# A change to a kernel

A Trainium2 kernel in raw Bass. Each change is traced through the code before it is run; then its result is given, and at the end why.

## The kernel

This version passes the check below. Parts that the changes do not touch are left out, as marked.

~~~python
import math
from contextlib import ExitStack
import numpy as np
import concourse.bass as bass
import concourse.mybir as mybir
F32 = mybir.dt.float32
F32R = mybir.dt.float32r
ALU = mybir.AluOpType
ACT = mybir.ActivationFunctionType
AX = mybir.AxisListType
C, H, W = 64, 56, 56
HW = H * W
G, CPG = 8, 8
EPS = 1e-5
NCH = 7
NX = 4
CH = HW // NCH
EARLY = 8
SPLIT_AT = 12
FOLD_AT = 24
FIRST = (slice(0, CH), slice(CH, 3 * CH), slice(3 * CH, HW))
NT = 25
HALF_KEYS = 24
PAIR = 2 * NT - 1
QC = 392
SC = 448
CT = HW // SC
NP = 3
SPARE = 1.6
GROUPS = [range(a, b) for a, b in ((0, 4), (4, 8), (8, 12), (12, 16), (16, 19), (19, 22), (22, 25))]
LAST_GROUPS = GROUPS[:-1] + [range(22, 24), range(24, 25)]
BATCHES = [range(0, 7), range(7, 13), range(13, 19), range(19, 25)]
RING = 10
HALF = 1536
POOL_OF = (2, 2, 2, 2, 2, 1, 0)
POOLED = [t for g, (r, m) in enumerate(zip(GROUPS, POOL_OF)) for t in (r[:m] if g else r[1:1 + m])]
POOLED_IN = 5
LAT = 60
HALO_LAST = (3, 4, 5, 6, 7, 8, 0, 1, 2)
LAST_ORDER = (3, 0, 2, 1)
TOP, CR = 16, 6
Z_MID = (HW * math.exp(1 / HW) + HW + math.e - 1) / 2
SUM = -1
def base(n):
    return PAIR * (n // 2) + (NT - 1) * (n % 2)
def keys_of(n, t):
    return t if n % 2 == 0 else t - 1 if t else HALF_KEYS
def tiles_of(s):
    p, r = divmod(s, PAIR)
    return ([(2 * p, r)] if r < NT else []) + ([(2 * p + 1, r - NT + 1)] if r >= NT - 1 else [])
def groups(n, n_img):
    return LAST_GROUPS if n == n_img - 1 else GROUPS
def group_of(t):
    return next(g for g, r in enumerate(GROUPS) if t in r)
def piece(m):
    s, c = divmod(m, NP)
    cuts = ((0, 3, 6, 7), (0, 2, 5, 7), (0, 1, 4, 7))[s % 3]
    k, bank = divmod(CT * s + cuts[c], 3)
    return s, cuts[c], cuts[c + 1], k, bank
def chunks(k, total):
    return [divmod(i, CT) for i in range(3 * k, min(3 * k + 3, CT * total))]
def copies(k, total):
    s, j = divmod(min(3 * k + 3, CT * total) - 1, CT)
    return next(m for m in range(NP * s, NP * s + NP) if piece(m)[1] <= j < piece(m)[2]) + 1
def scored(s):
    return (CT * s + 2) // 3
def group_of(t):
    return next(g for g, r in enumerate(GROUPS) if t in r)
def batch_of(t):
    return next(b for b, r in enumerate(BATCHES) if t in r)
class Fill:
    def __init__(self, kind, n, i, j, first, last, n_img):
        self.kind, self.n, self.i, self.j, self.first, self.last = kind, n, i, j, first, last
        tiles = BATCHES[i] if kind == "g" else groups(n, n_img)[i] if kind == "o" else GROUPS[i]
        width = {"g": 1, "o": 2, "z": 4}[kind]
        tiles = [t for t in tiles if kind != "z" or t not in POOLED]
        if kind == "z" and i == POOLED_IN:
            tiles.append(SUM)
        self.units = [[(t, h) for h in range(width)] for t in tiles]
def plan(n_img):
    total = PAIR * n_img // 2
    n_buf = scored(total)
    pre, main = [], []
    for n in range(n_img):
        for b, r in enumerate(BATCHES):
            f = base(n) - NT + 6 + 4 * b
            pre.append(Fill("g", n, b, 0, f if n else b // 2, f + 4 if n else b // 2 + 1, n_img))
        for g, r in enumerate(groups(n, n_img)):
            o = [Fill("o", n, g, p, base(n) + r[-1], 0, n_img) for p in range(4)]
            z = [Fill("z", n, g, i, base(n) + GROUPS[g][-1], 0, n_img) for i in range(2)] if g < len(GROUPS) else []
            main += o + z
    adds = [(n, t, h) for n in range(n_img) for t in POOLED for h in range(2)]
    conv = [(n, step) for n in range(n_img - 1) for step in range(20)]
    inf = float("inf")
    fills, ended, cleared = [], {}, {}
# ... lines 96 to 98 left out
    tp = ta = td = tg = 0.0
# ... lines 100 to 102 left out
    def units_at(f, after):
        t, h = f.units[after][0]
        return end_add.get((f.n, POOLED[-1], f.j), inf) + LAT if t == SUM else 0.0
    while n_a < 2 * total or main or cur is not None or n_ev < len(fills) or adds or conv:
# ... lines 107 to 128 left out
        best_p = min(t_s, t_op)
# ... lines 130 to 176 left out
            elif n_a % 2:
                end_a[n_a // 2 + 1] = ta
            else:
                end_p2[n_a // 2 - 1] = ta
            n_a += 1
        elif best_p == now:
            kind = "S" if t_s <= t_op else fills[cur].kind if cur is not None else pick[0].kind
            turn = 0 if cols[kind] == mode else 200 if kind == "S" else 140
            mode = cols[kind]
            if kind == "S":
                tp = t_s + sum(200 * len(tiles_of(s)) for s, _ in chunks(n_s, total)) + turn
                end_s[n_s] = tp + 160
                pe.append(("S", n_s, 0))
# ... lines 190 to 239 left out
def layer0(nc, ctx, memory, a, x, yd, hld, n_img):
    def sb(name, shape, dt=F32):
        return memory.enter_context(nc.sbuf_tensor("l0_" + name, shape, dt))
    def sem(name):
        return ctx.enter_context(nc.semaphore("l0_" + name))
    X2 = [sb(f"X2{i}", [128, HW]) for i in range(NX)]
    XH = [sb(f"XH{i}", [128, CH], F32R) for i in range(2)]
    XX = [sb(f"XX{i}", [128, CH], F32R) for i in range(4)]
    P2 = [sb(f"P2{i}", [128, 2, CH]) for i in range(3)]
    XB = [sb(f"XB{i}", [128, 4, CH]) for i in range(3)]
    U = [sb(f"U{i}", [128, 4, CH]) for i in range(3)]
    self_ = sb("self", [128, 3, 128])
    sel = sb("sel", [128, 3, 128], F32R)
    R = sb("R", [128, 32])
    vec = sb("vec", [128, 3])
    Mm = sb("Mm", [128, 128])
    W3 = sb("W3", [128, 2, 128])
    W2 = sb("W2", [128, 2, 128])
    W1 = sb("W1", [128, 2, 128])
    WT = sb("WT", [128, 2, 128])
# ... lines 260 to 263 left out
    YO = [sb(f"YO{i}", [128, HW]) for i in range(2)]
    TH = sb("TH", [128, HW // 4])
    HO = [sb(f"HO{i}", [128, HW // 4], F32R) for i in range(2)]
    LO = [sb(f"LO{i}", [128, HW // 4], F32R) for i in range(2)]
    SEL = memory.enter_context(nc.psum_tensor("l0_SEL", [128, 2, 2, 512], F32))
    TY = [memory.enter_context(nc.psum_tensor(f"l0_TY{i}", [128, 512], F32)) for i in range(4)]
# ... lines 270 to 273 left out
    s_mm = sem("mm")
# ... lines 275 to 287 left out
    p_y = sem("py")
    a_s = sem("as")
# ... lines 290 to 292 left out
    v_t = sem("vt")
    NU = NCH * n_img
    def t_use(u, j):
        return 4 * u + j + max(0, u - 1)
    def y_use(u):
        return 4 * min(u + 2, NU) + u
    def cols(u):
        return slice((u % NCH) * CH, (u % NCH + 1) * CH)
    def stored(e):
        for n in range(max(0, n_img - 2), n_img):
            e.wait_ge(s_st[n % 2], 64 * (n // 2 + 1))
            e.wait_ge(s_hl[n % 2], 128 * (n // 2 + 1))
    def read(e):
        e.wait_ge(a_s, 3 * NU)
        e.wait_ge(v_t, y_use(NU - 1) + 1)
    def sync(e, early, small):
        def load(n):
            if n >= NX:
                e.wait_ge(g_x, NCH * (n - NX + 1))
            for b in range(4):
                c = 32 * (b // 2)
                e.dma_start(X2[n % NX][32 * b:32 * b + 32, :], x[n, c:c + 32]).then_inc(s_ld[n % NX], 16)
        def load_first(part):
            w = FIRST[part]
            for b in range(4):
                c = 32 * (b // 2)
                e.dma_start(X2[0][32 * b:32 * b + 32, w], x[0, c:c + 32, w]).then_inc(s_l0[part] if part < 2 else s_ld[0], 16)
        def split_out(n):
            e.wait_ge(g_h, 2 * n + 2)
            for part, t in enumerate((HO[n % 2], LO[n % 2])):
                for j in range(4):
                    w = slice(HW // 4 * j, HW // 4 * (j + 1))
                    e.dma_start(hld[n, part, :, w], t[32 * j:32 * j + 32, :].bitcast(F32)).then_inc(s_hl[n % 2], 16)
        load_first(0)
        for k in range(2):
            e.dma_start(be3[64 * k:64 * k + 64, :, :].rearrange("p m c -> p (m c)"),
                        a["be3"][k].partition_broadcast(64)).then_inc(s_w3, 16)
        e.dma_start(W3[:, :, :], a["W3"]).then_inc(s_w3, 16)
        e.dma_start(W2[:, :, :], a["W2"]).then_inc(s_w2, 16)
        load_first(1)
        for dst, src in ((bias[:, :], a["bias"]), (R[:, :], a["R"])):
            e.dma_start(dst, src).then_inc(s_b, 16)
        load_first(2)
        small()
        for n in range(1, min(NX, n_img)):
            load(n)
        for n in range(n_img):
            e.wait_ge(v_t, y_use(NCH * n + NCH - 1) + 1)
            if n >= 1:
                e.wait_ge(g_h, 2 * n)
            for j in range(4):
                w = slice(HW // 4 * j, HW // 4 * (j + 1))
                for m in range(2):
                    e.dma_start(TH[32 * j + 16 * m:32 * j + 16 * m + 16, :], YO[n % 2][32 * m:32 * m + 16, w])\
                     .then_inc(s_th, 16)
            for m in range(4):
                e.dma_start(yd[n, 16 * m:16 * m + 16], YO[n % 2][32 * m:32 * m + 16, :]).then_inc(s_st[n % 2], 16)
            if n + NX < n_img:
                load(n + NX)
            if n >= 1:
                split_out(n - 1)
            if EARLY <= n < EARLY + 2 * len(early) and (n - EARLY) % 2 == 0:
                for i in range(2):
                    e.wait_ge(s_st[i], 64)
                    e.wait_ge(s_hl[i], 128)
                early[(n - EARLY) // 2]()
        split_out(n_img - 1)
        stored(e)
    def gpsimd(e):
        def masked(u):
            n = u // NCH
            if u in (0, 1):
                e.wait_ge(s_l0[u], 64)
            elif u % NCH == (3 if n == 0 else 0):
                e.wait_ge(s_ld[n % NX], 64 * (n // NX + 1))
            if u >= 2:
                e.wait_ge(g_x, u - 1)
            e.tensor_scalar(XH[u % 2][:, :], X2[n % NX][:, cols(u)], vec[:, 1:2], 0.0, ALU.mult, ALU.add)\
             .then_inc(g_m, 1)
        def parts(u):
            e.wait_ge(g_m, u + 1)
            if u >= 4:
                e.wait_ge(p_sel, 3 * (u - 3))
            e.tensor_tensor(XX[u % 4][:, :], X2[(u // NCH) % NX][:, cols(u)], XH[u % 2][:, :].bitcast(F32),
                            ALU.subtract).then_inc(g_x, 1)
        def split(n):
            e.wait_ge(s_th, 128 * (n + 1))
            if n >= 2:
                e.wait_ge(s_hl[n % 2], 128 * (n // 2))
            e.tensor_copy(HO[n % 2][:, :], TH[:, :]).then_inc(g_h, 1)
            e.wait_ge(g_h, 2 * n + 1)
            e.tensor_tensor(LO[n % 2][:, :], TH[:, :], HO[n % 2][:, :].bitcast(F32), ALU.subtract).then_inc(g_h, 1)
# ... lines 385 to 437 left out
        def outer(u, j):
            e.wait_ge(p_t, 2 * u + j // 2 + 1)
            e.wait_ge(a_s, 3 * u + 2 + j % 2)
            if u >= 3:
                e.wait_ge(p_y, u - 2)
            e.tensor_tensor(U[u % 3][:, j, :], TY[t_use(u, j) % 4][:, 0:CH], XB[u % 3][:, j, :], ALU.mult)\
             .then_inc(v_t, 1)
        def close(u):
            n = u // NCH
            e.wait_ge(p_y, u + 1)
            if u % NCH == 0 and n >= 2:
                e.wait_ge(s_st[n % 2], 64 * (n // 2))
                e.wait_ge(s_th, 128 * (n - 1))
            e.tensor_scalar(YO[n % 2][:, cols(u)], TY[y_use(u) % 4][:, 0:CH], bt[:, 0:1], None, ALU.add)\
             .then_inc(v_t, 1)
# ... lines 453 to 462 left out
    def tensor(e, ahead_of_last):
        def select(u, s):
            i = 3 * u + s
            if s == 0:
                e.wait_ge(g_x, u + 1)
            if i >= 2:
                e.wait_ge(a_s, i - 1)
            for h in range(2):
                r = slice(64 * h, 64 * h + 64)
                ins = e.matmul(SEL[:, i % 2, h, 0:CH], sel[r, s, :], XX[u % 4][r, :], start=True, stop=True)
            ins.then_inc(p_sel, 1)
        def products(u, h):
            if h == 0:
                e.wait_ge(a_s, 3 * u + 1)
            k = t_use(u, 2 * h + 1)
            if k >= 4:
                e.wait_ge(v_t, k - 3)
            for j in range(2):
                r = slice(64 * j, 64 * j + 64)
                ins = e.matmul(TY[t_use(u, 2 * h + j) % 4][:, 0:CH], WT[r, h, :], P2[u % 3][r, h, :],
                               start=True, stop=True)
            ins.then_inc(p_t, 1)
        def sums(u):
            e.wait_ge(v_t, max(t_use(u, 3) + 1, y_use(u) - 3))
            for m in range(4):
                ins = e.matmul(TY[y_use(u) % 4][32 * m:32 * m + 32, 0:CH], R[:, :], U[u % 3][:, m, :],
                               start=True, stop=True)
            ins.then_inc(p_y, 1)
        e.wait_ge(v_sel, 1)
        select(0, 0)
        select(0, 1)
        e.wait_ge(s_mm, 32)
        e.matmul(TY[0][:, 0:256], Mm[:, :], W1[:, :, :].rearrange("p m c -> p (m c)"), start=True, stop=False)
        e.wait_ge(v_w, 1)
        e.matmul(TY[0][:, 0:256], Mm[:, :], W3[:, :, :].rearrange("p m c -> p (m c)"), start=False, stop=False)
        e.wait_ge(v_w, 2)
        e.matmul(TY[0][:, 0:256], Mm[:, :], W2[:, :, :].rearrange("p m c -> p (m c)"), start=False, stop=True)\
         .then_inc(p_w, 1)
        select(0, 2)
        e.wait_ge(s_b, 32)
        e.wait_ge(v_wt, 1)
        for u in range(NU):
            ahead = u + 1 < NU
            if ahead:
                select(u + 1, 0)
            products(u, 0)
            if ahead:
                select(u + 1, 1)
            products(u, 1)
            if ahead:
                select(u + 1, 2)
            if u >= 1:
                sums(u - 1)
        e.wait_ge(a_s, 3 * NU)
        ahead_of_last()
        sums(NU - 1)
    return sync, gpsimd, scalar, vector, tensor, stored, read
def build(nc, a, out, n_img):
    x = a["x"].rearrange("n c h w -> n c (h w)")
    out = out.rearrange("n c h w -> n c (h w)")
    yd = nc.dram_tensor("yd", (n_img, C, HW), F32, kind="Internal").ap()
    hld = nc.dram_tensor("hld", (n_img, 2, 32, HW), F32, kind="Internal").ap()
    pe_order, dve_order, pool_order, fills, ended, _ = plan(n_img)
# ... lines 526 to 528 left out
    with ctx:
        def sb(name, shape, dt=F32):
            return ctx.enter_context(nc.sbuf_tensor("at_" + name, shape, dt))
        def sem(name):
            return ctx.enter_context(nc.semaphore("at_" + name))
        THM = [sb(f"THM{i}", [128, HW], F32R) for i in range(2)]
        THS = sb("THS", [128, 2 * HALF], F32R)
        THL = sb("THL", [128, 2, 128], F32R)
        YT = [sb(f"YT{i}", [65, 896]) for i in range(2)]
        GT = [sb(f"GT{i}", [128, NT, C]) for i in range(2)]
        ZC = sb("ZC", [98, 32])
        MX = sb("MX", [128, 4, NP])
        NM = sb("NM", [128, 4])
        ZS = sb("ZS", [128, 4])
        RZ = sb("RZ", [128, 4])
        ones = sb("ones", [128, 3, 32])
        WG = sb("WG", [65, C])
        bn1 = sb("bn1", [65, 5, C])
        bn2 = sb("bn2", [128, 5])
        bq = sb("bq", [128, 5])
        w9 = sb("w9", [128, 9])
        memory = ExitStack()
        with memory:
            l0_sync, l0_gpsimd, l0_scalar, l0_vector, l0_tensor, l0_stored, l0_read = layer0(
                nc, ctx, memory, a, x, yd, hld, n_img)
        ring = sb("ring", [128, RING, HW])
        ACC = sb("ACC", [128, 4, QC])
        ZACC = sb("ZACC", [128, 2, QC])
        OUTB = sb("OUTB", [128, HW // 2])
        CIN = sb("CIN", [128, 30, 58])
        ZB = sb("ZB", [128, 30, 56])
        ZP = sb("ZP", [128, HW])
        last = n_img - 1
        OUTL = GT[1 - last % 2][:, :, :].rearrange("p t c -> p (t c)")[:, 0:HW // 2]
        CINL = ZP[:, 0:30 * 58].rearrange("p (r w) -> p r w", w=58)
        taps = ring[:, (total - RING) % RING, 0:9 * 128].rearrange("p (v c) -> p v c", c=128)
        spread = THL[:, :, :].bitcast(F32).rearrange("p i (k c) -> p (i k) c", c=64)
        PS = ctx.enter_context(nc.psum_tensor("at_S", [128, 2, 3, 512], F32))
        AV = [ctx.enter_context(nc.psum_tensor(f"at_AV{i}", [128, 512], F32)) for i in range(2)]
        att = nc.dram_tensor("att", (2, C, HW), F32, kind="Internal").ap()
        zd = nc.dram_tensor("zd", (2, HW), F32, kind="Internal").ap()
        rzd = nc.dram_tensor("rzd", (2, HW), F32, kind="Internal").ap()
# ... lines 571 to 580 left out
        s_out = sem("out")
# ... lines 582 to 585 left out
        g_yt = sem("gyt")
# ... lines 587 to 601 left out
        v_fin = sem("vfin")
        v_m = sem("vm")
        v_r = sem("vr")
        v_ev = sem("vev")
# ... lines 606 to 611 left out
        def added(n, t, h):
            return 2 * (len(POOLED) * n + POOLED.index(t)) + h + 1
        def ready_at(n):
            return ended[index["o" if n == last else "z", n, len(groups(n, n_img)) - 1, 3 if n == last else 1]]
        def yt_of(k):
            if k in (2, 3):
                return THM[1][0:65, 896 * (k - 2):896 * (k - 1)].bitcast(F32)
            return YT[k % 2][:, :]
        @block.sync
        def _(e):
            def thm(n):
                if n >= 2:
                    e.wait_ge(pe_s, scored(base(n - 2) + NT))
                elif n == 1:
                    e.wait_ge(pe_f, index["g", 0, 3, 0] + 1)
                for blk in range(4):
                    e.dma_start(THM[n % 2][32 * blk:32 * blk + 32, :].bitcast(F32), hld[n, blk % 2]).then_inc(s_thm[n % 2], 16)
            def ths(n, h):
                lo, hi = (0, HALF) if h == 0 else (HALF, 2 * HALF)
                if n >= 1:
                    e.wait_ge(pe_s, scored(base(n - 1) + (n - 1) % 2 + (12 if h == 0 else 24)))
                for blk in range(4):
                    e.dma_start(THS[32 * blk:32 * blk + 32, lo:hi].bitcast(F32), hld[n, blk // 2, :, lo:hi])\
                     .then_inc(s_ths[h], 16)
            def thl(n):
                if n >= 2:
                    e.wait_ge(pe_s, scored(PAIR * (n // 2 - 1) + NT))
                i = n % 2
                for blk in range(4):
                    e.dma_start(THL[32 * blk:32 * blk + 32, i, 64 * i:64 * i + 64].bitcast(F32),
                                hld[n, blk // 2, :, 2 * HALF:]).then_inc(s_thl, 16)
            def yt(n, b):
                k = 4 * n + b
                if k >= 4:
                    k_ = k - 2 if k >= 6 else k - 4
                    e.wait_ge(pe_f, index["g", k_ // 4, k_ % 4, 0] + 1)
                r = BATCHES[b]
                lo, hi = 128 * r[0], min(128 * (r[-1] + 1), HW)
                e.dma_start(yt_of(k)[0:64, 0:hi - lo], yd[n, :, lo:hi]).then_inc(s_yt[k % 2], 16)
            def acc_out(n, kind, i):
                e.wait_ge(v_ev, index[kind, n, len(GROUPS) - 1, i] + 1)
                if kind == "o":
                    for h in range(2):
                        q = 4 * h + i
                        e.dma_start(att[n % 2, :, QC * q:QC * q + QC], ACC[64 * h:64 * h + 64, i, :])\
                         .then_inc(s_acc, 16)
                else:
                    for j in range(4):
                        q = 4 * i + j
                        e.dma_start(zd[n % 2, QC * q:QC * q + QC].rearrange("(o q) -> o q", o=1),
                                    ZACC[32 * j:32 * j + 1, i, :]).then_inc(s_acc, 16)
            def z_in(n):
                e.wait_ge(s_acc, 256 * (n + 1))
                e.dma_start(ZC[:, :], zd[n % 2].rearrange("(p f) -> p f", f=32)).then_inc(s_zc, 16)
            def z_out(n):
                e.wait_ge(v_rc, n + 1)
                e.dma_start(rzd[n % 2].rearrange("(p f) -> p f", f=32), ZC[:, :]).then_inc(s_rz, 16)
            def conv_in(n):
# ... lines 670 to 674 left out
                for p, r0, r1, d0, h in halves:
                    e.dma_start(CIN[p, d0:d0 + 29, 1:57],
                                att[n % 2, :, W * r0:W * r1].rearrange("c (r w) -> c r w", w=W)).then_inc(s_ep, 16)
                e.wait_ge(s_rz, 16 * (n + 1))
                for p, r0, r1, d0, h in halves:
                    e.dma_start(ZB[p, d0:d0 + 29, :].rearrange("p r w -> p (r w)"),
                                rzd[n % 2, W * r0:W * r1].partition_broadcast(64)).then_inc(s_ep, 16)
                if n >= 1:
                    e.wait_ge(s_out, 32 * n)
                for p, r0, r1, d0, h in halves:
                    e.dma_start(OUTB[p, :], yd[n, :, HW // 2 * h:HW // 2 * (h + 1)]).then_inc(s_ob, 16)
            def store(n):
                e.wait_ge(g_done, n + 1)
                for h in range(2):
                    e.dma_start(out[n, :, HW // 2 * h:HW // 2 * (h + 1)], OUTB[64 * h:64 * h + 64, :])\
                     .then_inc(s_out, 16)
            def last_in():
                if last:
                    e.wait_ge(pe_f, index["o", last - 1, len(GROUPS) - 1, 3] + 1)
                for h in range(2):
                    e.dma_start(OUTL[64 * h:64 * h + 64, :], yd[last, :, HW // 2 * h:HW // 2 * (h + 1)]).then_inc(s_ol, 16)
            def last_taps():
                e.wait_ge(pe_f, index["z", last, group_of(NT - RING), 1] + 1)
                if NT - RING in POOLED:
                    e.wait_ge(g_add, added(last, NT - RING, 1))
                e.dma_start(taps, a["taps"]).then_inc(s_tap, 16)
            def last_out():
                e.wait_ge(v_bd, 3)
                e.wait_ge(v_sc, 2)
                e.dma_start(CINL[0:64, 29, 1:57], CINL[64:128, 1, 1:57]).then_inc(s_halo, 16)
                e.dma_start(CINL[64:128, 0, 1:57], CINL[0:64, 28, 1:57]).then_inc(s_halo, 16)
                for part, (lo, hi) in enumerate(((0, W * TOP), (W * TOP, W * (TOP + CR)), (W * (TOP + CR), HW // 2))):
                    e.wait_ge(v_fin, part + 1)
                    for h in range(2):
                        e.dma_start(out[last, :, HW // 2 * h + lo:HW // 2 * h + hi], OUTL[64 * h:64 * h + 64, lo:hi])\
                         .then_inc(s_out, 16)
            todo = []
            for n in range(n_img):
                f = base(n)
                if n >= 1:
                    todo.append((f - NT + 1.2, thm, (n,)))
                    todo.append((f - NT + 14, ths, (n, 0)))
                    todo.append((f + 1.1, ths, (n, 1)))
                    for b in range(4):
                        todo.append((ended[index["g", n, b, 0]] - 5 + 0.01 * b, yt, (n, b)))
                if n >= 2:
                    todo.append((f - NT + 15, thl, (n,)))
# ... lines 722 to 735 left out
            def first_keys(h):
                for blk in range(2 * h, 2 * h + 2):
                    e.dma_start(THM[0][32 * blk:32 * blk + 32, :].bitcast(F32), hld[0, blk % 2]).then_inc(s_thm[0], 16)
            def shared_keys():
                e.wait_ge(g_ms, 7)
                for n in range(2):
                    thl(n)
            def first_y(h):
                e.wait_ge(g_yt, 3)
                for b in range(2 * h, 2 * h + 2):
                    yt(0, b)
            early = [lambda: first_keys(0), lambda: first_keys(1), lambda: ths(0, 0), lambda: ths(0, 1),
                     shared_keys, lambda: first_y(0), lambda: first_y(1)]
            def small():
                for dst, src in ((bn1[0:64, 4, :], a["wg"]), (w9[:, :], a["w9"])):
                    e.dma_start(dst, src).then_inc(s_c, 16)
            l0_sync(e, early, small)
            for _, f, args in sorted(todo, key=lambda v: v[0]):
                f(*args)
            e.wait_ge(s_out, 32 * n_img + 64)
        @block.gpsimd
        def _(e):
            e.memset(ones[:, 0, :], 1.0).then_inc(g_ms, 1)
            e.memset(ones[:, 1:3, :], 0.0).then_inc(g_ms, 1)
            e.wait_ge(g_ms, 2)
            for i in range(2):
                used, rest = (slice(64 * i, 64 * i + 64), slice(64 - 64 * i, 128 - 64 * i))
                e.memset(ones[used, 1 + i, :], 1.0).then_inc(g_ms, 1)
                e.memset(GT[i][rest, HALF_KEYS, :], 0.0).then_inc(g_ms, 1)
                e.wait_ge(g_ms, 4 + 2 * i)
            e.memset(THL[:, :, :].bitcast(F32), 0.0).then_inc(g_ms, 1)
            e.wait_ge(g_ms, 7)
            for i in range(2):
                e.memset(YT[i][64:65, :], 1.0).then_inc(g_yt, 1)
                e.wait_ge(g_yt, i + 1)
            e.memset(THM[1][64:65, 0:2 * 896].bitcast(F32), 1.0).then_inc(g_yt, 1)
            e.wait_ge(g_yt, 3)
            l0_gpsimd(e)
            l0_stored(e)
            e.memset(CIN[:, :, :], 0.0).then_inc(g_ms, 1)
            e.memset(ZB[:, :, :], 0.0).then_inc(g_ms, 1)
            k = [0]
            def link(ins):
                ins.then_inc(g_w, 1)
                k[0] += 1
                e.wait_ge(g_w, k[0])
            O3 = OUTB[:, :].rearrange("p (r w) -> p r w", w=W)
            T3 = ZB[:, 1:29, :]
            def add(n, t, h):
                s = base(n) + t
                v = ring[:, s % RING, HW // 2 * h:HW // 2 * (h + 1)]
# ... lines 787 to 825 left out
        def _(e):
            def roots(eps1, eps2):
                for dst, src in ((bn1[:, 0:4, :].rearrange("p a c -> p (a c)"), a["bn1"].partition_broadcast(65)),
                                 (bn2[:, 0:4], a["bn2"])):
                    e.dma_start(dst, src).then_inc(s_bn, 16)
                e.wait_ge(s_bn, 32)
                e.activation(bn1[:, 3, :], bn1[:, 3, :], ACT.Sqrt, bias=eps1).then_inc(a_sq, 1)
                e.activation(bn2[:, 3:4], bn2[:, 3:4], ACT.Sqrt, bias=eps2).then_inc(a_sq, 1)
            l0_scalar(e, roots)
            def first(s):
                i = s % 4
                e.wait_ge(v_nm, s + 1)
                if s >= 4:
                    e.wait_ge(v_r, s - 3)
                v = ring[:, s % RING, :]
                e.activation(v, v, ACT.Exp, bias=NM[:, i:i + 1], accum_out=ZS[:, i:i + 1]).then_inc(a_p1, 1)
            def second(s):
                i = s % 4
                e.wait_ge(v_r, s + 1)
                v = ring[:, s % RING, :]
                e.activation(v, v, ACT.Exp, scale=RZ[:, i:i + 1]).then_inc(a_p2, 1)
            for s in range(total + 1):
                if s < total:
                    first(s)
                if s >= 1:
                    second(s - 1)
            e.wait_ge(s_ol, 32)
            e.wait_ge(v_wt, 1)
            e.activation(OUTL, OUTL, ACT.Identity, bias=bq[:, 4:5]).then_inc(a_ol, 1)
        @block.vector
        def _(e):
            def fold(i):
                if i == 0:
                    e.wait_ge(a_sq, 2)
                    e.wait_ge(s_bn, 32)
                    e.wait_ge(s_c, 32)
                    e.reciprocal(bn1[:, 3, :], bn1[:, 3, :]).then_inc(v_w, 1)
                elif i == 4:
                    e.wait_ge(v_w, 1)
                    e.tensor_tensor(bn1[:, 0, :], bn1[:, 0, :], bn1[:, 3, :], ALU.mult).then_inc(v_w, 1)
                elif i == 8:
                    e.wait_ge(v_w, 2)
                    e.tensor_tensor(bn1[:, 2, :], bn1[:, 2, :], bn1[:, 0, :], ALU.mult).then_inc(v_w, 1)
                elif i == 12:
                    e.tensor_tensor(WG[0:64, :], bn1[0:64, 4, :], bn1[0:64, 0, :], ALU.mult).then_inc(v_w, 1)
                elif i == 16:
                    e.wait_ge(v_w, 3)
                    e.tensor_tensor(WG[64:65, :], bn1[64:65, 1, :], bn1[64:65, 2, :], ALU.subtract).then_inc(v_w, 1)
                elif i == 20:
                    e.reciprocal(bq[:, 0:1], bn2[:, 3:4]).then_inc(v_w, 1)
                elif i == 24:
                    e.wait_ge(v_w, 6)
                    e.tensor_tensor(bq[:, 1:2], bn2[:, 0:1], bq[:, 0:1], ALU.mult).then_inc(v_w, 1)
                elif i == 28:
                    e.wait_ge(v_w, 7)
                    e.tensor_tensor(bq[:, 2:3], bn2[:, 2:3], bq[:, 1:2], ALU.mult).then_inc(v_w, 1)
                elif i == 32:
                    e.wait_ge(v_w, 8)
                    e.tensor_tensor(bq[:, 4:5], bn2[:, 1:2], bq[:, 2:3], ALU.subtract).then_inc(v_w, 1)
                elif i == 36:
                    e.tensor_scalar(bq[:, 3:4], bq[:, 1:2], float(W) / float(H), None, ALU.mult).then_inc(v_w, 1)
                elif i == 40:
                    e.wait_ge(v_w, 10)
                    e.tensor_scalar(w9[:, :], w9[:, :], bq[:, 3:4], None, ALU.mult).then_inc(v_wt, 1)
            def copy(m):
                s, a_, b, k, bank = piece(m)
                i, c = s % 4, m % NP
                e.wait_ge(pe_s, k + 1)
                if s >= RING and c == 0:
                    for n, u in tiles_of(s - RING):
                        e.wait_ge(pe_f, index["z", n, group_of(u), 1] + 1)
                        if u in POOLED:
                            e.wait_ge(g_add, added(n, u, 1))
                if s >= 4 and c == 0:
                    e.wait_ge(v_nm, s - 3)
                e.tensor_scalar(ring[:, s % RING, SC * a_:SC * b].rearrange("p (b w) -> p b w", w=SC),
                                PS[:, k % 2, bank:bank + b - a_, 0:SC], 1.0, None, ALU.mult, ALU.max,
                                accum_out=MX[:, i, c:c + 1]).then_inc(v_m, 1)
            def negmax(s):
                i = s % 4
                e.wait_ge(v_m, NP * (s + 1))
                if s >= 4:
                    e.wait_ge(a_p1, s - 3)
                e.tensor_reduce(NM[:, i:i + 1], MX[:, i, :], axis=AX.X, op=ALU.max, negate=True)\
                 .then_inc(v_nm, 1)
            def recip(s):
                i = s % 4
                e.wait_ge(a_p1, s + 1)
                if s >= 4:
                    e.wait_ge(a_p2, s - 3)
                e.reciprocal(RZ[:, i:i + 1], ZS[:, i:i + 1]).then_inc(v_r, 1)
            def shares(n):
                e.wait_ge(s_zc, 16 * (n + 1))
                e.reciprocal(ZC[:, :], ZC[:, :]).then_inc(v_rc, 1)
            def last_prepare():
                e.wait_ge(pe_f, index["z", last, POOLED_IN, 1] + 1)
                for r in (CINL[:, 0, :], CINL[:, 29, :], CINL[:, 1:29, 0:58:57]):
                    e.memset(r, 0.0).then_inc(v_bd, 1)
            def last_rows():
                e.wait_ge(v_ev, len(fills))
                for i, k_ in enumerate(LAST_ORDER):
                    e.wait_ge(pe_b, i + 1)
                    e.scalar_tensor_tensor(out=CINL[:, 1 + 7 * k_:8 + 7 * k_, 1:57],
                                           in0=PS[:, i // 3, i % 3, 0:QC].rearrange("p (r w) -> p r w", w=W), scalar=2 / Z_MID,
                                           in1=ACC[:, k_, :].rearrange("p (r w) -> p r w", w=W), op0=ALU.add, op1=ALU.mult)\
                     .then_inc(v_sc, 1)
                e.wait_ge(v_bd, 3)
                e.wait_ge(v_sc, 4)
                e.wait_ge(a_ol, 1)
                O3 = OUTL.rearrange("p (r w) -> p r w", w=W)
                for k_, v in enumerate(HALO_LAST):
                    i, j = divmod(v, 3)
                    if k_ == 6:
                        e.wait_ge(s_halo, 32)
                    ins = e.scalar_tensor_tensor(out=O3[:, 0:TOP, :], in0=CINL[:, i:i + TOP, j:j + 56], scalar=w9[:, v:v + 1],
                                                 in1=O3[:, 0:TOP, :], op0=ALU.mult, op1=ALU.add)
                    if k_ < 8:
                        ins.then_inc(v_tap, 1)
                        e.wait_ge(v_tap, k_ + 1)
                    else:
                        ins.then_inc(v_fin, 1)
                for c in range(2):
                    r = TOP + CR * c
                    e.wait_ge(pe_c, c + 1)
                    e.scalar_tensor_tensor(out=O3[:, r:r + CR, :], in0=AV[c][:, 0:CR * W].rearrange("p (r w) -> p r w", w=W),
                                           scalar=bq[:, 3:4], in1=O3[:, r:r + CR, :], op0=ALU.mult, op1=ALU.add).then_inc(v_fin, 1)
            def evacuate(f):
                fl, src = fills[f], AV[f % 2]
                e.wait_ge(pe_f, f + 1)
                if fl.kind == "g":
                    r = BATCHES[fl.i]
                    full = [t for t in r if t != HALF_KEYS]
                    h = 64 * (fl.n % 2)
                    spans = [(slice(0, 128), full[0], len(full))] + [(slice(h, h + 64), HALF_KEYS, 1)] * (HALF_KEYS in r)
                    for p, t0, m in spans:
                        o = t0 - r[0]
                        v = src[p, 64 * o:64 * (o + m)].rearrange("p (t c) -> p t c", c=64)
                        ins = e.tensor_scalar(GT[fl.n % 2][p, t0:t0 + m, :], v, 0.0, 6.0, ALU.max, ALU.min)
                elif fl.kind == "o":
                    v = ACC[:, fl.j, :]
                    if fl.i == 0:
                        if fl.n >= 1:
                            e.wait_ge(s_acc, 256 * fl.n)
                        else:
                            l0_stored(e)
                        ins = e.tensor_copy(v, src[:, 0:QC])
                    else:
                        ins = e.tensor_tensor(v, src[:, 0:QC], v, ALU.add)
                else:
                    v = ZACC[:, fl.j, :]
                    if fl.i == 0:
                        if fl.n >= 1:
                            e.wait_ge(s_acc, 256 * fl.n)
                        else:
                            l0_stored(e)
                        ins = e.tensor_copy(v, src[:, 0:QC])
                    else:
                        ins = e.tensor_tensor(v, src[:, 0:QC], v, ALU.add)
                ins.then_inc(v_ev, 1)
            l0_vector(e, fold, lambda: copy(0))
            acts = {"M": copy, "nm": negmax, "r": recip, "ev": evacuate}
            for n in range(last):
                late = dve_order.index(("ev", index["z", n, len(GROUPS) - 1, 1])) + 14
                dve_order.insert(late, ("rc", n))
            dve_order.insert(dve_order.index(("ev", index["o", last, len(GROUPS) - 1, 0])), ("lp",))
            acts["rc"] = shares
            acts["lp"] = last_prepare
            for what, *args in dve_order[1:]:
                acts[what](*args)
            last_rows()
        @block.tensor
        def _(e):
            def scores(k):
                if k >= 2:
                    e.wait_ge(v_m, copies(k - 2, total))
                for bank, (s, j) in enumerate(chunks(k, total)):
                    of = tiles_of(s)
                    if j == 0:
                        for n, t in of:
                            if t == 0:
                                e.wait_ge(s_thm[n % 2], 64 * (n // 2 + 1))
                            if keys_of(n, t) in (0, 12):
                                e.wait_ge(s_ths[keys_of(n, t) // 12], 64 * (n + 1))
                        if len(of) == 2:
                            e.wait_ge(s_thl, 128 * (of[0][0] // 2 + 1))
                    for i, (n, t) in enumerate(of):
                        q = 128 * keys_of(n, t)
                        own = THS[:, q:q + 128] if len(of) == 1 else THL[:, i, :]
                        ins = e.matmul(PS[:, k % 2, bank, 0:SC], own, THM[n % 2][:, SC * j:SC * j + SC],
                                       start=(i == 0), stop=(i == len(of) - 1))
                ins.then_inc(pe_s, 1)
            def unit(f, i):
                fl = fills[f]
                dst = AV[f % 2]
                t = fl.units[i][0][0]
                if t == SUM:
                    e.wait_ge(g_add, added(fl.n, POOLED[-1], fl.j))
                if i == 0:
                    if f >= 2:
                        e.wait_ge(v_ev, f - 1)
                    if fl.kind == "g":
                        if fl.n == 0 and fl.i == 0:
                            e.wait_ge(v_wt, 1)
                        k = 4 * fl.n + fl.i
                        e.wait_ge(s_yt[k % 2], 16 * (k // 2 + 1))
                    else:
                        e.wait_ge(a_p2, fl.first + 1)
                        e.wait_ge(v_ev, index["g", fl.n, 3, 0] + 1)
                slot = (base(fl.n) + t) % RING
                part = 0 if t == SUM or keys_of(fl.n, t) != HALF_KEYS else 1 + fl.n % 2
                for _, j in fl.units[i]:
                    if fl.kind == "g":
                        o = t - BATCHES[fl.i][0]
                        a_, b = (128 * o, 128 * o + 128) if t != HALF_KEYS else (128 * o - 64 * (fl.n % 2), 128 * o + 64)
                        ins = e.matmul(dst[0:b - a_, 64 * o:64 * o + 64], yt_of(4 * fl.n + fl.i)[:, a_:b],
                                       WG[:, :], start=True, stop=True)
                    elif fl.kind == "o":
                        q = QC * (4 * j + fl.j)
                        ins = e.matmul(dst[64 * j:64 * j + 64, 0:QC], GT[fl.n % 2][:, keys_of(fl.n, t), :],
                                       ring[:, slot, q:q + QC],
                                       start=(i == 0), stop=(i == len(fl.units) - 1))
                    else:
                        q = QC * (4 * fl.j + j)
                        v = ZP[:, q:q + QC] if t == SUM else ring[:, slot, q:q + QC]
                        ins = e.matmul(dst[32 * j:32 * j + 32, 0:QC], ones[:, part, :], v,
                                       start=(i == 0), stop=(i == len(fl.units) - 1))
                if i == len(fl.units) - 1:
                    ins.then_inc(pe_f, 1)
            l0_tensor(e, lambda: scores(0))
            l0_read(e)
            e.wait_ge(g_ms, 7)
            e.wait_ge(g_yt, 3)
            for what, f, i in pe_order[1:]:
                if what == "S":
                    scores(f)
                else:
                    unit(f, i)
            e.wait_ge(g_cl, 5)
            e.wait_ge(v_m, NP * total)
            e.wait_ge(v_ev, index["z", last, len(GROUPS) - 1, 1] + 1)
            for i, k in enumerate(LAST_ORDER):
                for h in range(2):
                    ins = e.matmul(PS[64 * h:64 * h + 64, i // 3, i % 3, 0:QC], spread[:, k, :], ZACC[:, h, :],
                                   start=True, stop=True)
                ins.then_inc(pe_b, 1)
            e.wait_ge(s_tap, 16)
            e.wait_ge(v_ev, len(fills))
            e.wait_ge(v_bd, 3)
            e.wait_ge(v_sc, 3)
            for c in range(2):
                for k, v in enumerate(range(9)):
                    i, j = divmod(v, 3)
                    if c == 1 and v == 6:
                        e.wait_ge(s_halo, 32)
                    r = TOP + CR * c + i
                    ins = e.matmul(AV[c][:, 0:CR * W], taps[:, v, :], CINL[:, r:r + CR, j:j + 56], start=(v == 0), stop=(v == 8))
                ins.then_inc(pe_c, 1)
def tables():
    pairs = [(i, j) for i in range(8) for j in range(i, 8) if i // 4 == j // 4]
    one = len(pairs) + 8
    sel = np.zeros((128, 3, 128), np.float32)
    vec = np.zeros((128, 3), np.float32)
    vec[:, 2] = EPS
    red = np.zeros((128, 32), np.float32)
    mm = np.zeros((128, 128), np.float32)
    for gl in range(4):
        b = 32 * gl
        for r, (i, j) in enumerate(pairs):
            mm[b + r, b + r] = 1.0 if i == j else 0.5
            if i != j:
                for v in (i, j):
                    mm[b + r, b + pairs.index((v, v))] = -0.5
        for v in range(8):
            mm[b + len(pairs) + v, b + len(pairs) + v] = 0.5
            mm[b + len(pairs) + v, b + pairs.index((v, v))] = -0.5
            mm[b + len(pairs) + v, b + one] = -0.5
        mm[b + one, b + one] = 1.0
        vec[b + len(pairs):b + one + 1, 0] = 1.0
        for h in range(2):
            for part in range(2):
                c = 64 * h + 32 * part + 8 * gl
                for r, form in enumerate(pairs + [(v,) for v in range(8)]):
                    for v in form:
                        sel[c + v, 0, b + r] = 1.0
                for o in range(8):
                    for i in range(8):
                        sel[c + i, 1 + gl // 2, 64 * (gl % 2) + 8 * o + i] = 1.0
    for h in range(2):
        vec[64 * h + 32:64 * h + 64, 1] = 1.0
    for gg in range(2):
        for o in range(8):
            red[64 * gg + 8 * o:64 * gg + 8 * o + 8, 8 * gg + o] = 1.0
    return sel, vec, red, mm, pairs
def lay_out(inputs):
# ... lines 1120 to 1135 left out
    def rows(v):
        return np.repeat(v, 8).reshape(2, 2, 128).transpose(1, 0, 2).reshape(2, 256)
    def gapped(v):
        return np.concatenate([np.asarray(v).reshape(4, 16), np.zeros((4, 16), f)], 1).reshape(128)
# ... lines 1140 to 1143 left out
    bn2 = np.stack([np.tile(vec[k], 2) for k in ("gamma2", "beta2", "mean2", "var2")], 1)
# ... lines 1145 to 1154 left out
def program(nc, arrays):
    a = {}
    for name, v in arrays.items():
        a[name] = nc.dram_tensor(f"in_{name}", v.shape, mybir.dt.from_np(v.dtype), kind="ExternalInput").ap()
    n_img = arrays["x"].shape[0]
    out = nc.dram_tensor("out_0", (n_img, C, H, W), F32, kind="ExternalOutput").ap()
    build(nc, a, out, n_img)
def kernel(**inputs):
    import concourse.bacc as bacc
    from concourse.bass_utils import run_bass_kernel_spmd
    arrays = {k: np.ascontiguousarray(v) for k, v in lay_out(inputs).items()}
    nc = bacc.Bacc("TRN2", target_bir_lowering=False, num_devices=1, dynamic_dma_scratch_size=1024)
    program(nc, arrays)
    r = run_bass_kernel_spmd(nc, [{f"in_{k}": v for k, v in arrays.items()}], core_ids=[0])
    return r.results[0]["out_0"]
~~~

## The check

Each version is built for the chip and then run in the instruction-level simulator with its race detector on. The run must end, and the outputs must be finite and agree with the reference within bounds. A version can fail by a data race, a semaphore race, a deadlock, NaN or inf, wrong values, a read of memory that it has not written, or a refusal by the build. The simulator fills memory that was never written with NaN and refuses most reads of bytes that still belong to an earlier tile.

## Change 1, to the kernel above

~~~diff
--- before.py
+++ after.py
@@ -27,6 +27,7 @@
 CT = HW // SC
 NP = 3
 SPARE = 1.6
+WARM_FROM, WARM_SHARE, WARM_EACH = 400, 0.85, 175
 GROUPS = [range(a, b) for a, b in ((0, 4), (4, 8), (8, 12), (12, 16), (16, 19), (19, 22), (22, 25))]
 LAST_GROUPS = GROUPS[:-1] + [range(22, 24), range(24, 25)]
 BATCHES = [range(0, 7), range(7, 13), range(13, 19), range(19, 25)]
@@ -38,7 +39,8 @@
 LAT = 60
 HALO_LAST = (3, 4, 5, 6, 7, 8, 0, 1, 2)
 LAST_ORDER = (3, 0, 2, 1)
-TOP, CR = 16, 6
+TOP = 15
+BELOW = ((15, 22), (22, 28))
 Z_MID = (HW * math.exp(1 / HW) + HW + math.e - 1) / 2
 SUM = -1
 def base(n):
@@ -84,7 +86,7 @@
     for n in range(n_img):
         for b, r in enumerate(BATCHES):
             f = base(n) - NT + 6 + 4 * b
-            pre.append(Fill("g", n, b, 0, f if n else b // 2, f + 4 if n else b // 2 + 1, n_img))
+            pre.append(Fill("g", n, b, 0, f + 3 * (n == 1) if n else 2, f + 4 + 3 * (n == 1) if n else 4, n_img))
         for g, r in enumerate(groups(n, n_img)):
             o = [Fill("o", n, g, p, base(n) + r[-1], 0, n_img) for p in range(4)]
             z = [Fill("z", n, g, i, base(n) + GROUPS[g][-1], 0, n_img) for i in range(2)] if g < len(GROUPS) else []
@@ -180,6 +182,8 @@
                 end_p2[n_a // 2 - 1] = ta
             n_a += 1
         elif best_p == now:
+            if main and main[0].first == GROUPS[0][-1] and main[0].j == 0 and best_p - tp > WARM_FROM:
+                pe.append(("warm", int((best_p - tp) * WARM_SHARE / WARM_EACH), len(fills)))
             kind = "S" if t_s <= t_op else fills[cur].kind if cur is not None else pick[0].kind
             turn = 0 if cols[kind] == mode else 200 if kind == "S" else 140
             mode = cols[kind]
@@ -302,9 +306,12 @@
         for n in range(max(0, n_img - 2), n_img):
             e.wait_ge(s_st[n % 2], 64 * (n // 2 + 1))
             e.wait_ge(s_hl[n % 2], 128 * (n // 2 + 1))
-    def read(e):
+    def selected(e):
         e.wait_ge(a_s, 3 * NU)
-        e.wait_ge(v_t, y_use(NU - 1) + 1)
+    def multiplied(e):
+        e.wait_ge(v_t, t_use(NU - 1, 3) + 1)
+    def closed(e, last):
+        e.wait_ge(v_t, y_use(NU - 1 if last else NU - 2) + 1)
     def sync(e, early, small):
         def load(n):
             if n >= NX:
@@ -488,11 +495,11 @@
                 ins = e.matmul(TY[y_use(u) % 4][32 * m:32 * m + 32, 0:CH], R[:, :], U[u % 3][:, m, :],
                                start=True, stop=True)
             ins.then_inc(p_y, 1)
+        e.wait_ge(s_mm, 32)
+        e.matmul(TY[0][:, 0:256], Mm[:, :], W1[:, :, :].rearrange("p m c -> p (m c)"), start=True, stop=False)
         e.wait_ge(v_sel, 1)
         select(0, 0)
         select(0, 1)
-        e.wait_ge(s_mm, 32)
-        e.matmul(TY[0][:, 0:256], Mm[:, :], W1[:, :, :].rearrange("p m c -> p (m c)"), start=True, stop=False)
         e.wait_ge(v_w, 1)
         e.matmul(TY[0][:, 0:256], Mm[:, :], W3[:, :, :].rearrange("p m c -> p (m c)"), start=False, stop=False)
         e.wait_ge(v_w, 2)
@@ -503,9 +510,11 @@
         e.wait_ge(v_wt, 1)
         for u in range(NU):
             ahead = u + 1 < NU
-            if ahead:
+            if ahead and u:
                 select(u + 1, 0)
             products(u, 0)
+            if u == 0:
+                select(1, 0)
             if ahead:
                 select(u + 1, 1)
             products(u, 1)
@@ -513,10 +522,10 @@
                 select(u + 1, 2)
             if u >= 1:
                 sums(u - 1)
-        e.wait_ge(a_s, 3 * NU)
+        selected(e)
         ahead_of_last()
         sums(NU - 1)
-    return sync, gpsimd, scalar, vector, tensor, stored, read
+    return sync, gpsimd, scalar, vector, tensor, stored, multiplied, closed
 def build(nc, a, out, n_img):
     x = a["x"].rearrange("n c h w -> n c (h w)")
     out = out.rearrange("n c h w -> n c (h w)")
@@ -549,7 +558,7 @@
         w9 = sb("w9", [128, 9])
         memory = ExitStack()
         with memory:
-            l0_sync, l0_gpsimd, l0_scalar, l0_vector, l0_tensor, l0_stored, l0_read = layer0(
+            l0_sync, l0_gpsimd, l0_scalar, l0_vector, l0_tensor, l0_stored, l0_multiplied, l0_closed = layer0(
                 nc, ctx, memory, a, x, yd, hld, n_img)
         ring = sb("ring", [128, RING, HW])
         ACC = sb("ACC", [128, 4, QC])
@@ -617,6 +626,11 @@
             if k in (2, 3):
                 return THM[1][0:65, 896 * (k - 2):896 * (k - 1)].bitcast(F32)
             return YT[k % 2][:, :]
+        def last_store(e, h):
+            for done, lo, hi in ((1, 0, W * TOP), (3, W * TOP, HW // 2)):
+                e.wait_ge(v_fin, done)
+                e.dma_start(out[last, :, HW // 2 * h + lo:HW // 2 * h + hi], OUTL[64 * h:64 * h + 64, lo:hi])\
+                 .then_inc(s_out, 16)
         @block.sync
         def _(e):
             def thm(n):
@@ -703,16 +717,12 @@
                 e.wait_ge(v_sc, 2)
                 e.dma_start(CINL[0:64, 29, 1:57], CINL[64:128, 1, 1:57]).then_inc(s_halo, 16)
                 e.dma_start(CINL[64:128, 0, 1:57], CINL[0:64, 28, 1:57]).then_inc(s_halo, 16)
-                for part, (lo, hi) in enumerate(((0, W * TOP), (W * TOP, W * (TOP + CR)), (W * (TOP + CR), HW // 2))):
-                    e.wait_ge(v_fin, part + 1)
-                    for h in range(2):
-                        e.dma_start(out[last, :, HW // 2 * h + lo:HW // 2 * h + hi], OUTL[64 * h:64 * h + 64, lo:hi])\
-                         .then_inc(s_out, 16)
+                last_store(e, 0)
             todo = []
             for n in range(n_img):
                 f = base(n)
                 if n >= 1:
-                    todo.append((f - NT + 1.2, thm, (n,)))
+                    todo.append((f - NT + (1.2 if n > 1 else 9), thm, (n,)))
                     todo.append((f - NT + 14, ths, (n, 0)))
                     todo.append((f + 1.1, ths, (n, 1)))
                     for b in range(4):
@@ -752,7 +762,7 @@
             l0_sync(e, early, small)
             for _, f, args in sorted(todo, key=lambda v: v[0]):
                 f(*args)
-            e.wait_ge(s_out, 32 * n_img + 64)
+            e.wait_ge(s_out, 32 * n_img + 32)
         @block.gpsimd
         def _(e):
             e.memset(ones[:, 0, :], 1.0).then_inc(g_ms, 1)
@@ -852,6 +862,7 @@
             e.wait_ge(s_ol, 32)
             e.wait_ge(v_wt, 1)
             e.activation(OUTL, OUTL, ACT.Identity, bias=bq[:, 4:5]).then_inc(a_ol, 1)
+            last_store(e, 1)
         @block.vector
         def _(e):
             def fold(i):
@@ -944,11 +955,10 @@
                         e.wait_ge(v_tap, k_ + 1)
                     else:
                         ins.then_inc(v_fin, 1)
-                for c in range(2):
-                    r = TOP + CR * c
+                for c, (r0, r1) in enumerate(BELOW):
                     e.wait_ge(pe_c, c + 1)
-                    e.scalar_tensor_tensor(out=O3[:, r:r + CR, :], in0=AV[c][:, 0:CR * W].rearrange("p (r w) -> p r w", w=W),
-                                           scalar=bq[:, 3:4], in1=O3[:, r:r + CR, :], op0=ALU.mult, op1=ALU.add).then_inc(v_fin, 1)
+                    e.scalar_tensor_tensor(out=O3[:, r0:r1, :], in0=AV[c][:, 0:W * (r1 - r0)].rearrange("p (r w) -> p r w", w=W),
+                                           scalar=bq[:, 3:4], in1=O3[:, r0:r1, :], op0=ALU.mult, op1=ALU.add).then_inc(v_fin, 1)
             def evacuate(f):
                 fl, src = fills[f], AV[f % 2]
                 e.wait_ge(pe_f, f + 1)
@@ -982,7 +992,11 @@
                     else:
                         ins = e.tensor_tensor(v, src[:, 0:QC], v, ALU.add)
                 ins.then_inc(v_ev, 1)
-            l0_vector(e, fold, lambda: copy(0))
+            def first_tile():
+                for m in range(NP):
+                    copy(m)
+                negmax(0)
+            l0_vector(e, fold, first_tile)
             acts = {"M": copy, "nm": negmax, "r": recip, "ev": evacuate}
             for n in range(last):
                 late = dve_order.index(("ev", index["z", n, len(GROUPS) - 1, 1])) + 14
@@ -990,7 +1004,7 @@
             dve_order.insert(dve_order.index(("ev", index["o", last, len(GROUPS) - 1, 0])), ("lp",))
             acts["rc"] = shares
             acts["lp"] = last_prepare
-            for what, *args in dve_order[1:]:
+            for what, *args in dve_order[NP + 1:]:
                 acts[what](*args)
             last_rows()
         @block.tensor
@@ -1014,6 +1028,14 @@
                         ins = e.matmul(PS[:, k % 2, bank, 0:SC], own, THM[n % 2][:, SC * j:SC * j + SC],
                                        start=(i == 0), stop=(i == len(of) - 1))
                 ins.then_inc(pe_s, 1)
+            def warm(k, f):
+                if f >= 2:
+                    e.wait_ge(v_ev, f - 1)
+                else:
+                    l0_closed(e, f == 1)
+                o = ones[:, :, :].rearrange("p i c -> p (i c)")
+                for _ in range(k):
+                    e.matmul(AV[f % 2][0:96, 0:96], o, o, start=True, stop=True)
             def unit(f, i):
                 fl = fills[f]
                 dst = AV[f % 2]
@@ -1052,13 +1074,17 @@
                 if i == len(fl.units) - 1:
                     ins.then_inc(pe_f, 1)
             l0_tensor(e, lambda: scores(0))
-            l0_read(e)
+            l0_multiplied(e)
             e.wait_ge(g_ms, 7)
-            e.wait_ge(g_yt, 3)
             for what, f, i in pe_order[1:]:
                 if what == "S":
                     scores(f)
+                elif what == "warm":
+                    warm(f, i)
                 else:
+                    if i == 0 and f < 2:
+                        l0_closed(e, f == 1)
+                        e.wait_ge(g_yt, 3)
                     unit(f, i)
             e.wait_ge(g_cl, 5)
             e.wait_ge(v_m, NP * total)
@@ -1072,13 +1098,13 @@
             e.wait_ge(v_ev, len(fills))
             e.wait_ge(v_bd, 3)
             e.wait_ge(v_sc, 3)
-            for c in range(2):
-                for k, v in enumerate(range(9)):
+            for c, (r0, r1) in enumerate(BELOW):
+                for v in range(9):
                     i, j = divmod(v, 3)
                     if c == 1 and v == 6:
                         e.wait_ge(s_halo, 32)
-                    r = TOP + CR * c + i
-                    ins = e.matmul(AV[c][:, 0:CR * W], taps[:, v, :], CINL[:, r:r + CR, j:j + 56], start=(v == 0), stop=(v == 8))
+                    ins = e.matmul(AV[c][:, 0:W * (r1 - r0)], taps[:, v, :], CINL[:, r0 + i:r1 + i, j:j + 56],
+                                   start=(v == 0), stop=(v == 8))
                 ins.then_inc(pe_c, 1)
 def tables():
     pairs = [(i, j) for i in range(8) for j in range(i, 8) if i // 4 == j // 4]
~~~

### Trace

1. Hunks in order:
- Constants: `WARM_*`, `TOP = 15`, `BELOW` replacing `CR`.
- `plan`: `g` fills of image 0 get first/last 2/4, those of image 1 move by 3; `("warm", count, len(fills))` entries go into `pe`.
- `read` becomes `selected`, `multiplied`, `closed` (semaphores `a_s`, `v_t`).
- l0 `tensor`: the W1 matmul on `TY[0]` moves before `select(0, 0)`; `select(1, 0)` moves after `products(0, 0)`.
- `last_store`: half 0 on sync, half 1 on scalar, two parts each (`v_fin`, `s_out`); the final `s_out` total changes.
- `thm(1)` goes later in `todo`.
- Vector: `BELOW` loop; `first_tile` runs three copies and `negmax(0)`; `dve_order[NP + 1:]`.
- Tensor: `warm` writes AV; `l0_multiplied` first, `l0_closed` and `g_yt` before fills 0 and 1; tap loop over `BELOW`.

2. PSUM overlay. `SEL` is 4 banks and the `TY`s are 4, so all 8 are used. After `memory` closes, `PS` (6 banks) covers SEL and TY0, TY1; AV0 is TY2 and AV1 is TY3, if allocation is sequential. `scores(0)` writes banks 0-2 after `selected`, that is after `a_s` reaches 3·NU. `scores(1)` writes SEL's last bank, TY0 and TY1, now after `multiplied` only.

3. Is TY0 or TY1 still being read then? `t_use(NU-1, j)` is 5NU-6+j and `multiplied` waits for 5NU-2. `y_use(NU-2)` = 5NU-2 and `y_use(NU-1)` = 5NU-1. The `early` list of 7 runs at n = 8..20, so n_img is at least 21; 32 is the natural size, though it is not printed. NU = 224 gives 1118 % 4 = 2 and 1119 % 4 = 3. The two pending closes read TY2 and TY3, so `scores(1)` touches only drained banks. AV0 (f = 0) waits for the close of NU-2 and AV1 (f = 1) for that of NU-1, which is exactly the mapping in `l0_closed(e, f == 1)`. It holds for any n_img divisible by 4.

4. Does `first_tile` deadlock? `piece(0..2)` gives k = 0, 1, 2, so the vector engine needs `pe_s` 1, 2, 3. On the PE, `scores(0)`, `sums(NU-1)` and `multiplied` come first. `sums(NU-1)` waits for v_t = max(5NU-2, 5NU-4), met by the outers. Then `pe_order[1:]` follows; `scores(2)` needs `copies(0)` = 1, which is copy 0. The cycle would need a PE entry before `scores(2)` that waits for a close placed after `first_tile`.

5. Which entries can come there? The `g` fills have first 2, later than slot 0's scores. A `warm` could come before `scores(2)`: the PE idles there while copy 0 runs, and `main[0].first` is 3. It would have f = 0 and wait only for the close of NU-2. The `y_use` formula orders that close after the last outers, as the last step of a loop that closes u-1; the hook mirrors `ahead_of_last`, before the last close. The call's exact place is in the left-out vector lines. Nothing printed shows a cycle: f = 1 needs an opened fill, which the new first of 2 puts later.

6. `dve_order[NP + 1:]` assumes that the first four entries are M0, M1, M2, nm0. Could M3 precede nm0? `piece(3)` is s = 1, k = 2, bank 1, so it becomes ready with the same score group as M2. The pick rule is left out. With the `g` fills at 2 no early `ev` stands between. The order remains unproved; a mismatch would drop a copy and repeat a negmax.

7. SBUF for the early copies: `ring` slot 0 is 12544 bytes, the same as `X2[0]`. Copies 1 and 2 widen the write from 1344 columns to all 3136. Pool's reads of `X2[0]` are behind `g_x`, which the PE waits for in `select` before its last `p_sel`, and the copies wait on `pe_s`. Ordered.

8. `warm`: lhsT and rhs are both `ones` flattened to [128, 96] F32 in SBUF, output AV[0:96, 0:96], one bank. `ones` is filled by `g_ms` memsets and `e.wait_ge(g_ms, 7)` precedes the loop. For f ≥ 2 it waits for v_ev f-1, so fill f-2 has left that bank; an open fill is f-1 in the other bank. The later real fill begins with `start=True`, which clears bits per bank and quadrant as the Trainium skill's PSUM page states, so junk is overwritten. Could the added v_ev wait cycle? Fill f needs the same wait anyway, but warm may come before a score. Fill f-2 ended on the PE before the idle gap of 400, so its evacuation should precede copies of a later score; the deciding pick lines are left out.

9. l0 reorder: W1 waits `s_mm` 32 as before and TY0 is untouched by selects. `products(0, 0)` needs a_s 1, produced from `select(0, 0)`; it does not need `select(1, 0)`. TY0's weights were read before `v_wt` 1.

10. `g_yt` moved: the only readers of the ones row are `g` units, and fill 0 waits for it. `thm(1)` at key 8 still precedes scores at slot 24 and waits for fill `g` 0,3, now planned around slots 2 to 4; THM[1] holds y batches 2 and 3 until then.

11. Tail. Top: rows 0..14 read CINL 0..16. BELOW c = 0 reads CINL 15..23; `v_sc` 3 covers blocks 3, 0, 2, which are rows 22-28, 1-7, 15-21. That suffices. c = 1 reads 22..29, with row 29 only at i = 2, v ≥ 6, after `s_halo` 32. Widths are 392 and 336, within a bank of 512. Rows 15+7+6 = 28 complete the half.

12. Stores: parts end at 840 and 1568, gated on `v_fin` 1 and 3. Increments: 32·(n_img-1) + 4·16 = 32·n_img + 32, the new total. Could scalar's increments satisfy an earlier `s_out` wait in `conv_in`? `v_fin` 1 needs `s_halo`, issued by sync in `last_out`, which should follow the `conv_in` calls on that queue; its position is in left-out lines. Scalar issues its stores after its own activation, and the vector engine waits `a_ol`, so no cycle appears.

13. Weighing: the riskiest new access is `scores(1)` over TY0/TY1 with two closes pending, closed by `e.wait_ge(v_t, t_use(NU - 1, 3) + 1)` and the bank arithmetic. What remains open is the planner's order (first four vector entries, warm against evacuations) in unseen lines. No printed line shows a fault, so a pass is forecast.

Verdict before the run: it passes the check (chance of passing: 77 in 100).

### Result

The version passed the check. It also gave the right result on a Trainium2 chip.

## Why change 1 passed

A near version failed with a data race:

~~~text
PsumBankConflict: PSUM bank conflict (core 0): DVE READ(at_S) and the earlier PE WRITE(at_S) both use PSUM bank 0, partitions 0-31, and nothing orders them: the earlier instruction is PE instruction #3151 and engine DVE is only synchronized with PE instructions through #3138.
Prior Instruction I-37202 :  PE Matmult out=[dt.float32@at_S_set+448:[[3072, 96], [1, 64]]] in=[dt.float32@at_ones_set:[[96, 128], [1, 64]], dt.float32@at_ones_set:[[96, 128], [1, 96]]] start_tensor_calc=True stop_tensor_calc=True tile_size=(128, 128) tile_position=(0, 0) 
[cut]
~~~

From that version to this one:

~~~diff
--- before.py
+++ after.py
@@ -28,5 +28,5 @@
 NP = 3
 SPARE = 1.6
-WARM_FROM, WARM_SHARE, WARM_EACH = 400, 0.85, 130
+WARM_FROM, WARM_SHARE, WARM_EACH = 400, 0.85, 175
 GROUPS = [range(a, b) for a, b in ((0, 4), (4, 8), (8, 12), (12, 16), (16, 19), (19, 22), (22, 25))]
 LAST_GROUPS = GROUPS[:-1] + [range(22, 24), range(24, 25)]
@@ -184,5 +184,5 @@
         elif best_p == now:
             if main and main[0].first == GROUPS[0][-1] and main[0].j == 0 and best_p - tp > WARM_FROM:
-                pe.append(("warm", int((best_p - tp) * WARM_SHARE / WARM_EACH), 0))
+                pe.append(("warm", int((best_p - tp) * WARM_SHARE / WARM_EACH), len(fills)))
             kind = "S" if t_s <= t_op else fills[cur].kind if cur is not None else pick[0].kind
             turn = 0 if cols[kind] == mode else 200 if kind == "S" else 140
@@ -311,6 +311,6 @@
     def multiplied(e):
         e.wait_ge(v_t, t_use(NU - 1, 3) + 1)
-    def closed(e):
-        e.wait_ge(v_t, y_use(NU - 1) + 1)
+    def closed(e, last):
+        e.wait_ge(v_t, y_use(NU - 1 if last else NU - 2) + 1)
     def sync(e, early, small):
         def load(n):
@@ -1029,8 +1029,12 @@
                                        start=(i == 0), stop=(i == len(of) - 1))
                 ins.then_inc(pe_s, 1)
-            def warm(k):
+            def warm(k, f):
+                if f >= 2:
+                    e.wait_ge(v_ev, f - 1)
+                else:
+                    l0_closed(e, f == 1)
+                o = ones[:, :, :].rearrange("p i c -> p (i c)")
                 for _ in range(k):
-                    e.matmul(PS[0:96, 0, 0, SC:512], ones[:, :, :].rearrange("p i c -> p (i c)"),
-                             ones[:, :, :].rearrange("p i c -> p (i c)")[:, 0:64], start=True, stop=True)
+                    e.matmul(AV[f % 2][0:96, 0:96], o, o, start=True, stop=True)
             def unit(f, i):
                 fl = fills[f]
@@ -1077,8 +1081,8 @@
                     scores(f)
                 elif what == "warm":
-                    warm(f)
+                    warm(f, i)
                 else:
-                    if (f, i) == (0, 0):
-                        l0_closed(e)
+                    if i == 0 and f < 2:
+                        l0_closed(e, f == 1)
                         e.wait_ge(g_yt, 3)
                     unit(f, i)
~~~

The weak place is `warm`: its matmuls increment no semaphore, so each needs a PSUM bank that no other engine is using. In the near version they wrote `PS[0:96, 0, 0, SC:512]`, bank 0 of `at_S`. `copy` reads columns `0:SC` of that bank after `e.wait_ge(pe_s, k + 1)`, which covers the PE's work through that score group's last matmul, not warm matmuls issued after it. The message fits: DVE READ(at_S) against Matmult I-37202 at offset 448, with DVE synchronized through PE #3138 and the write at #3151. The columns are disjoint. The deciding rule, in both the message and the PSUM page, is that bank and 32-partition quadrant count, not address. The page measured such collisions as a hardware error; the near version on a chip is not run.

Now `e.matmul(AV[f % 2][0:96, 0:96], o, o, start=True, stop=True)` uses the bank of the next fill. Before it, `e.wait_ge(v_ev, f - 1)` shows that fill f-2 has been evacuated, or `l0_closed(e, f == 1)` shows that the close on that bank has run. After it, the next DVE reader, `evacuate(f)`, waits `e.wait_ge(pe_f, f + 1)`. The last matmul of fill f makes that increment; it follows the warm ones, and the TensorE page has matmuls complete in program order. The fill's `start=(i == 0)` or `start=True` discards the junk.

The trace in hindsight. The forecast was right. Step 8 decided it, with step 3's bank map for f = 0 and 1: `warm` stays in AV behind `v_ev` or `l0_closed`. Step 8 did not state the other half, that `evacuate(f)` waits for a `pe_f` raised after the warm matmuls. Step 13 ranked `scores(1)` over TY0/TY1 as riskiest, whereas the near version failed at `warm`.

Recounted: 5NU-2 and 5NU-1, 1344 and 3136 columns, 392 and 336, 840, 32·n_img + 32.

Steps 5, 6, 8 and 12 rested partly on left-out lines: where `first_tile` is called, the planner's picks, the place of `last_out`. Step 2 assumed sequential PSUM allocation. The pass settles these doubts for this build in the simulator, and the chip gave the right result.

To carry over. When filler matmuls that signal nothing are added to keep TensorE busy, check by PSUM bank and quadrant, not by column, that a wait drains the bank's earlier reader and that the next reader waits on a later matmul's increment.
